# A change to a kernel

A Trainium2 kernel in raw Bass. Each change is traced through the code before it is run; then its result is given, and at the end why.

## The inputs

The reference program's inputs, by name, type and shape:

~~~text
x: float32 [6250, 64]
src: int32 [200000]
dst: int32 [200000]
edge_attr_32: float32 [200000, 32]
edge_type_4: int32 [200000]
L0_gnn_W: float32 [4, 64, 64]
L0_gnn_b: float32 [4, 64]
L0_gnn_w_ih: float32 [192, 64]
L0_gnn_w_hh: float32 [192, 64]
L0_gnn_b_ih: float32 [192]
L0_gnn_b_hh: float32 [192]
L1_gnn_W: float32 [64, 64]
L1_gnn_a: float32 [1, 128]
L3_gnn_u: float32 [16, 1]
L3_gnn_W1: float32 [97, 128]
L3_gnn_b1: float32 [128]
L3_gnn_W2: float32 [128, 64]
L3_gnn_b2: float32 [64]
~~~

## The kernel

This version passes the check below. Parts that the changes do not touch are left out, as marked.

~~~python
import concourse.bass as bass
from concourse import mybir
from contextlib import ExitStack
from itertools import count
F32 = mybir.dt.float32
BF16 = mybir.dt.bfloat16
F16 = mybir.dt.float16
F32R = mybir.dt.float32r
I32 = mybir.dt.int32
U16 = mybir.dt.uint16
U8 = mybir.dt.uint8
ALU = mybir.AluOpType
ACT = mybir.ActivationFunctionType
AX = mybir.AxisListType
P = 128
N = 6250
NB = 49
NP = NB * P
# ... lines 19 to 29 left out
SW = 2048
# ... lines 31 to 37 left out
MARK = 1 << 29
# ... lines 39 to 45 left out
SEG = 256
NSG = SW // SEG
LIVE = -(-E // SW)
NX = -(-LIVE * NSG // P)
# ... lines 50 to 61 left out
LOT = 7
NL = NB // LOT
HALF = 25 * P
SPEC = 24
QW = 1568
# ... lines 67 to 150 left out
TURNS, COMPARED, LAST = handed_over()
def build(nc, x, src, dst, attr, etype, W0, b0, wih, whh, bih, bhh, W1g, a1, u3, W13, b13, W23, b23, out):
# ... lines 153 to 171 left out
    def sb(st, name, shape, dt=F32):
        return st.enter_context(nc.sbuf_tensor(f"{name}_{next(made)}", shape, dt))
    ps_all = top.enter_context(nc.psum_tensor("ps_all", [P, 8 * 512], F32))
    def bank(b, n=1):
        return ps_all[:, b * 512:(b + n) * 512]
    def along(ap, n):
        p, k = ap.shape
        return ap.rearrange("p (k a) -> p k a", a=1).broadcast_to((p, k, n))
    def across(ap, k):
        p, n = ap.shape
        return ap.rearrange("p (a n) -> p a n", a=1).broadcast_to((p, k, n))
# ... lines 183 to 200 left out
    with top:
# ... lines 202 to 212 left out
        key2_d = nc.dram_tensor("key2_d", (P * SW,), I32).ap()
        exF_d = nc.dram_tensor("exF_d", (3, NSG, P), F32).ap()
        exT_d = nc.dram_tensor("exT_d", (XR,), I32).ap()
# ... lines 216 to 221 left out
        ident = sb(top, "ident", [P, P])
        tri = sb(top, "tri", [P, P])
        ones = sb(top, "ones", [P, P])
# ... lines 225 to 227 left out
        endI = sb(top, "endI", [P, NB], I32)
        rowI = sb(top, "rowI", [P, NB], I32)
        cross = sb(top, "cross", [P, NB])
        ex = {n: sb(top, "ex_" + n, [P, NSG]) for n in ("src", "dst", "type", "cnt")}
        X = sb(top, "X", [P, NB, D])
        core = ExitStack()
        G = sb(core, "G", [P, NP])
        with Phase() as ph:
            t = "g_"
            s_ld = sems(ph, *(t + f"piece{k}" for k in range(4)))
            s_cx = sems(ph, t + "compared0", t + "compared1")
            s_pt = sems(ph, t + "keysturned0", t + "keysturned1")
            s_ye = sems(ph, t + "partners0", t + "partners1")
            (s_c, s_z, s_zt, s_in, s_keys, s_v, s_pl, s_ix0, s_ct0, s_ixp, s_ctp, s_ix, s_ct, s_wz, s_xl, s_wl, s_tp, s_wt,
             s_var, s_dev, s_f, s_tr, s_cp, s_zero, s_zx) = sems(ph, *(t + n for n in (
                 "const", "cleared", "zerotile", "edges", "keys", "dve", "nextkeys", "places", "counts", "placesturned",
                 "countsturned", "placed", "counted", "rawclear", "features", "weights", "weightsturned", "weightsset",
# ... lines 245 to 263 left out
            idxT = sb(ph, "idxT", [P, SW], I32)
            cT = sb(ph, "cT", [P, SW], U8)
            one8 = sb(ph, "one8", [P, 1], U8)
            eid = sb(ph, "eid", [P, EC], I32)
# ... lines 268 to 277 left out
            MK = [flat[:, 512 + k * (QW // 4):512 + (k + 1) * (QW // 4)].bitcast(U8) for k in range(2)]
            r32 = flat[:, 4 * GW + 5 * P + NX * D:4 * GW + 5 * P + NX * D + KT * D]
            idxF = idxT[:, :].bitcast(F32)
            tt = [idxF[:, k * GW:(k + 1) * GW] for k in range(2)]
            nn = [idxF[:, (2 + k) * GW:(3 + k) * GW] for k in range(2)]
            Wg = [sb(ph, f"Wg{h}", [P, 4 * D]) for h in range(2)]
            Wt = [sb(ph, f"Wt{h}", [P, KT * D]) for h in range(2)]
            biasB = sb(ph, "biasB", [P, KT * D])
            gb = sb(ph, "gb", [P, 4])
            brow = sb(ph, "brow", [1, 6 * D])
# ... lines 288 to 293 stand in the diff
            i8 = {n: sb(ph, "i_" + n, [P, NSG], I32) for n in ("a", "b", "src", "at", "place", "msg")}
            i1 = {n: sb(ph, "j_" + n, [P, 1], I32) for n in ("a", "b", "to", "spare")}
            exT = sb(ph, "exT", [P, NX], I32)
            edge = sb(ph, "edge", [P, NB], I32)
            below = sb(ph, "below", [P, NB])
            need = sb(ph, "need", [1, NB], I32)
            exC = sb(ph, "exC", [P, NX])
# ... lines 301 to 305 left out
            srcI, dstI, etI, t1, t2 = (slot(k, LC, I32) for k in range(5))
            same, runs = slot(5, SW + 1), slot(6, SW)
# ... lines 308 to 312 left out
            Xb = [R1[:, k * SW:(k + 1) * SW] for k in range(2)]
            yb = R1[:, 2 * SW:2 * SW + 1024]
# ... lines 315 to 320 left out
            accs = bank(0, 7).rearrange("p (b n) -> p b n", b=7)
            psT = bank(7)[:, 0:KT * D]
            psE = [bank(k)[:, 0:KT * D] for k in range(2)]
# ... lines 324 to 326 left out
            def turned(b, h):
                return bank(4 * b + 2 * h, 2)
# ... lines 329 to 334 left out
                    eng.wait_ge(s_us, n - 5)
            def rz_of(st, j):
                if j % 3 < 2:
                    return RZ[j % 3]
                free = ring[:, (PPS * (st + 1) - 2) % 6, :].bitcast(F32)
                return free[:, 0:2 * GW].rearrange("p (k n) -> p k n", k=2)
            def contracted(st, eng):
# ... lines 342 to 347 stand in the diff
                pool.memset(ones[:, :], 1.0).then_inc(s_z, 1)
                pool.iota(iota[:, :], [[1, P]], base=0, channel_multiplier=0,
                          allow_small_or_imprecise_dtypes=True).then_inc(s_c, 1)
                pool.iota(six[:, :], [[1, 1]], base=0, channel_multiplier=1,
                          allow_small_or_imprecise_dtypes=True).then_inc(s_c, 1)
                pool.wait_ge(s_z, 2)
                pool.affine_select(out=ident[:, :], in_=ident[:, :], compare_op=ALU.not_equal, fill=1.0, base=0,
                                   pattern=[[-1, P]], channel_multiplier=1).then_inc(s_c, 1)
                pool.affine_select(out=tri[:, :], in_=ones[:, :], compare_op=ALU.is_gt, fill=0.0, base=0,
                                   pattern=[[1, P]], channel_multiplier=-1).then_inc(s_c, 1)
                pool.iota(idxT[:, :], [[1, SW]], base=0, channel_multiplier=SW).then_inc(s_c, 1)
# ... lines 359 to 362 left out
                def extra_placed():
                    pool.wait_ge(s_exo, 1)
                    pool.wait_ge(s_zx, 16 * 4)
                    for j in range(NSG):
                        pool.indirect_dma_start(ext_d, bass.IndirectOffsetOnAxis(i8["place"][:, j:j + 1], 0),
                                                one8[:, :], None).then_inc(s_xs, 16)
                def gathered(st):
                    if st == 0:
                        pool.wait_ge(s_ext, 32)
                    n = NB * (st + 1)
                    for k in range(3):
                        pool.wait_ge(s_td[k], 16 * ((n + 2 - k) // 3))
# ... lines 375 to 385 stand in the diff
                    col = a * P + g
                    pool.indirect_dma_start(mat_d, bass.IndirectOffsetOnAxis(idxT[:, col:col + 1], 0),
                                            cT[:, col:col + 1], None).then_inc(s_sc[g % 8], 16)
                    if k == EXTRA_GROUP * GC:
                        extra_placed()
                        gathered(0)
                last = NGC - 1
                pool.wait_ge(s_sc[last % 8], sum(16 * (min(NCOL, (x + 1) * GC) - x * GC) for x in range(last % 8, NGC, 8)))
                pool.sem_inc(s_done, 1)
# ... lines 395 to 399 left out
                for n in range(NS):
# ... lines 401 to 411 left out
                    if 0 <= j < NSG:
# ... lines 413 to 430 left out
                pool.wait_ge(s_cw, 32 * NSG)
            @block.sync
            def _(sp):
                cut = 112
                for tile, a in ((srcI, src), (dstI, dst), (etI, etype)):
                    for lo, hi in ((0, cut), (cut, LP)):
                        sp.dma_start(tile[lo:hi, :], a[lo * LC:hi * LC].rearrange("(p c) -> p c", c=LC)).then_inc(s_in, 16)
# ... lines 438 to 443 left out
                for k in range(4):
                    lo, hi = k * 2 * NP, min((k + 1) * 2 * NP, NX * NP)
                    sp.dma_start(wide[:, lo:hi], z8[:, 0:hi - lo]).then_inc(s_zx, 16)
# ... lines 447 to 451 left out
                for st in range(STEPS):
                    for c in walk(st):
# ... lines 454 to 458 left out
                        for k in range(pieces(c)):
# ... lines 460 to 462 left out
                            if st == 0 and c == NB and k == 0:
                                sp.wait_ge(s_xs, 16 * NSG)
# ... lines 465 to 478 left out
            def _(pe):
                def sorting(n):
                    for t in range(ROUNDS):
                        for h in range(2):
                            at, cur = TURNS[t][h]
                            pe.wait_ge(s_cx[n], at)
                            to = turned(t % 2, h)
                            for a in range(8):
                                col = (8 * h + a) * P
                                mm = pe.transpose(to[:, a * P:(a + 1) * P], Xb[cur][:, col:col + P], ident[:, :])
# ... lines 489 to 501 stand in the diff
                    pe.transpose(psw[:, k, :], raw8[:, k, :], ident[:, :])
                pe.matmul(bank(6)[0:1, 64:64 + NB], ones[:, 0:1], below[:, :], start=True, stop=True)
                one = ones[0:1, 0:1]
                for rows in (slice(0, D), slice(D, 2 * D)):
                    for c, parts in enumerate(((0, 3), (1, 4), (2,), (5,))):
                        for n, r in enumerate(parts):
                            mm = pe.matmul(bank(6)[rows, c:c + 1], brow[:, r * D:(r + 1) * D], one, start=n == 0,
# ... lines 509 to 511 left out
                pst = [bank(2 + 2 * k, 2).rearrange("p (k m) -> p k m", k=8) for k in range(2)]
                for i in range(NL):
                    if i >= 2:
                        pe.wait_ge(s_cp, i - 1)
                    for k in range(LOT):
                        mm = pe.transpose(pst[i % 2][:, k, :], S[:, i * LOT + k, :], ident[:, :])
# ... lines 518 to 521 left out
                def product(c, to):
                    at = slice(c * P, (c + 1) * P)
# ... lines 524 to 528 left out
                def pair(n, lhsT, j, first):
                    for h in range(2):
                        mm = pe.matmul(accs[h * D:(h + 1) * D, j, 0:GW], lhsT,
                                       ring[:, n % 6, h * HQ + j * GW:h * HQ + (j + 1) * GW], start=first, stop=True,
# ... lines 533 to 559 left out
                def gates(st):
                    for j in range(NG):
# ... lines 562 to 569 left out
                        for k in range(4):
                            for h in range(2):
                                rows = slice(D, P) if h == 0 else slice(0, D)
                                mm = pe.matmul(bank(4 * (j % 2) + k)[rows, 0:GW], Wg[h][:, k * D:(k + 1) * D],
# ... lines 574 to 599 left out
            def _(act):
                def sorting(n):
                    for t in range(ROUNDS):
                        k = 12 + t // 2
                        for h in range(2):
                            act.wait_ge(s_pt[n], 2 * t + h + 1)
                            v, y = turned(t % 2, h), yb[:, h * 512:(h + 1) * 512]
                            if t % 2 == 0 and k < LEVELS:
# ... lines 608 to 610 left out
                                act.activation(y[:, :, 0, :], v[:, :, 0, 1, :], ACT.Copy, scale=-1.0)
                                act.activation(y[:, :, 1, :], v[:, :, 1, 1, :], ACT.Copy).then_inc(s_ye[n], 1)
                            else:
                                v = v.rearrange("p (o t d) -> p o t d", t=2, d=D)
                                y = y.rearrange("p (o d) -> p o d", d=D)
                                act.activation(y, v[:, :, 1, :], ACT.Copy,
# ... lines 617 to 624 left out
                        (raw8[:, 4, D:2 * D], W0v[0:P, :]), (raw8[:, 5, D:2 * D], W0v[P:2 * P, :]),
                        (raw8[:, 6, 0:D], W0v[0:P, :]), (raw8[:, 7, 0:D], W0v[P:2 * P, :]),
                        (brow[:, 0:3 * D], bih.rearrange("(a n) -> a n", a=1)),
                        (brow[:, 3 * D:6 * D], bhh.rearrange("(a n) -> a n", a=1))):
                    act.dma_start(dst_ap, src_ap).then_inc(s_wl, 16)
                act.dma_start(biasB[:, :], b0.rearrange("(a k) h -> a (k h)", a=1).broadcast_to((P, KT * D))).then_inc(s_xl, 16)
                act.wait_ge(s_keys, 1)
# ... lines 632 to 641 stand in the diff
                    act.dma_start(exF_d[k, :, :].rearrange("j p -> p j"), ex[n][:, :],
                                  allow_slow_non_contiguous=True).then_inc(s_exl, 16)
                act.dma_start(exT_d[0:live].rearrange("(j p) -> p j", p=LIVE), i8["msg"][0:LIVE, :],
                              allow_slow_non_contiguous=True).then_inc(s_exl, 16)
                act.dma_start(exC_d[0:live].rearrange("(j p) -> p j", p=LIVE), ex["cnt"][0:LIVE, :],
                              allow_slow_non_contiguous=True).then_inc(s_exl, 16)
                act.dma_start(exT_d[live:XR].rearrange("(p a) -> p a", a=1), e1["now"][0:over, :].bitcast(I32),
                              allow_slow_non_contiguous=True).then_inc(s_exl, 16)
                act.dma_start(exC_d[live:XR].rearrange("(p a) -> p a", a=1), e1["now"][0:over, :],
                              allow_slow_non_contiguous=True).then_inc(s_exl, 16)
                act.dma_start(csum_d[NP * NP:NP * NP + P, :], e1["now"][:, :]).then_inc(s_exl, 16)
                act.wait_ge(s_exl, 16 * 8)
                act.dma_start(exT[:, :], exT_d.rearrange("(g r) -> r g", r=P), allow_slow_non_contiguous=True).then_inc(s_ext, 16)
                act.dma_start(exC[:, :], exC_d.rearrange("(g r) -> r g", r=P), allow_slow_non_contiguous=True).then_inc(s_ext, 16)
                norm_act(act, lnT, s_var, s_dev)
                for i in range(NL):
                    act.wait_ge(s_tr, i + 1)
                    ps = bank(2 + 2 * (i % 2), 2)[:, 0:LOT * P]
                    lo, hi = i * LOT * P, (i + 1) * LOT * P
                    mid = min(max(HQ, lo), hi)
                    for rows, a, b in ((slice(D, P), lo, mid), (slice(0, D), mid, hi)):
                        if b > a:
                            cp = act.activation(G[rows, a:b], ps[rows, a - lo:b - lo], ACT.Copy)
                    cp.then_inc(s_cp, 1)
                sorting(1)
                act.wait_ge(s_cx[1], COMPARED)
                act.dma_start(key2_d.rearrange("(p c) -> p c", p=P), Xb[LAST].bitcast(I32)).then_inc(s_k2o, 16)
# ... lines 669 to 671 left out
                act.dma_start(srcK[1:P, 0:1], srcK[0:P - 1, EC:EC + 1], allow_slow_non_contiguous=True).then_inc(s_k2s, 16)
# ... lines 673 to 678 left out
                def upto(last):
                    nonlocal converted
                    while converted <= last:
                        n = converted
                        if WIDENED[n][0] == "act":
# ... lines 684 to 686 left out
                            act.activation(to[:, 0, :], two[:, 0, :], ACT.Copy)
                            act.activation(to[:, 1, :], two[:, 1, :], ACT.Copy).then_inc(s_cva, 1)
                        converted += 1
                def sums_out(c, lo, hi):
                    for o in range(lo, hi):
                        n = c * NQ + o
                        own, to = all4[:, o * QW:(o + 1) * QW], MK[o % 2] if c < NB - 1 else MKlast
# ... lines 694 to 701 left out
                        act.activation(to, own, ACT.Sign).then_inc(s_mk, 1)
# ... lines 703 to 715 left out
                def stored(n):
# ... lines 717 to 725 left out
                    if part == 0 and j < NSG:
                        if j:
                            act.wait_ge(s_cv, j)
                        act.dma_start(exB, exF_d[:, j, :].rearrange("(a k) n -> a k n", a=1).broadcast_to((P, 3, P))).then_inc(s_exb, 16)
                def grown(st):
# ... lines 731 to 734 left out
                    for j in range(NG):
                        act.activation(G[0:D, j * GW:(j + 1) * GW], accs[0:D, j, 0:GW], ACT.Copy).then_inc(s_eva, 1)
                    def sigmoids(j):
# ... lines 738 to 740 left out
                        for k in range(2):
                            sg = act.activation(rz_of(st, j)[:, k, :], bank(4 * (j % 2) + k)[:, 0:GW], ACT.Sigmoid,
# ... lines 743 to 776 left out
            def _(dve):
                link = Chain(dve, s_v)
                def sorting(n):
                    done, at, cur = 0, [0, 0], [0, 0]
                    def half(buf, h):
                        return Xb[buf][:, h * 1024:(h + 1) * 1024]
                    def ended(ins, halves):
                        nonlocal done
                        done += 1
                        ins.then_inc(s_cx[n], 1)
                        for h in halves:
                            at[h], cur[h] = done, 1 - cur[h]
                    def ready(h):
                        if at[h]:
                            dve.wait_ge(s_cx[n], at[h])
# ... lines 792 to 810 left out
                    def whole_stage():
                        for h in range(2):
                            ready(h)
                        a, b = (Xb[k].rearrange("p (t d) -> p t d", t=2) for k in (cur[0], 1 - cur[0]))
# ... lines 815 to 862 left out
                    assert done == COMPARED and cur == [LAST, LAST]
                    dve.wait_ge(s_cx[n], COMPARED)
                def odd_negated():
                    odd = Xb[0].rearrange("p (c t) -> p c t", t=2)[:, :, 1]
                    link(dve.tensor_scalar(odd, odd, -1.0, None, ALU.mult))
                dve.memset(zt, 0.0).then_inc(s_zt, 1)
                link(dve.memset(Xb[0], PAD))
# ... lines 870 to 874 left out
                link(dve.memset(nx[:, :], -1.0))
                dve.wait_ge(s_c, 5)
                link(dve.tensor_scalar(idxT[:, :], idxT[:, :], TRASH | MARK, None, ALU.bitwise_or))
                link(dve.tensor_copy(i1["a"][:, :], six[:, :]))
                link(dve.tensor_scalar(i1["b"][:, :], i1["a"][:, :], 1, None, ALU.bitwise_and))
# ... lines 880 to 883 left out
                link(dve.tensor_scalar(edge[:, :], iota[:, 0:NB], float(CB), float(CB), ALU.mult, ALU.add))
                link(dve.tensor_scalar(edge[:, :], edge[:, :], 16, MARK, ALU.logical_shift_left, ALU.bitwise_or))
                v = slice(0, LP)
                dve.wait_ge(s_in, 96)
                link(dve.tensor_scalar(t1[v, :], srcI[v, :], 1, None, ALU.bitwise_and))
                link(dve.tensor_scalar(srcI[v, :], srcI[v, :], 1, None, ALU.arith_shift_right))
                link(dve.scalar_tensor_tensor(srcI[v, :], t1[v, :], float(HQ), srcI[v, :], ALU.mult, ALU.add))
                link(dve.scalar_tensor_tensor(t1[v, :], etI[v, :], float(NP), dstI[v, :], ALU.mult, ALU.add))
                link(dve.tensor_scalar(t2[v, :], t1[v, :], 9, None, ALU.arith_shift_right))
                dve.tensor_scalar(t1[v, :], t1[v, :], 511, MARK, ALU.bitwise_and, ALU.bitwise_or)
                link(dve.scalar_tensor_tensor(t2[v, :], srcI[v, :], float(CB), t2[v, :], ALU.mult, ALU.add))
                link(dve.tensor_scalar(t2[v, :], t2[v, :], 9, None, ALU.logical_shift_left))
                link(dve.tensor_tensor(Xb[0].bitcast(I32)[v, 0:LC], t1[v, :], t2[v, :], ALU.bitwise_or))
# ... lines 897 to 924 stand in the diff
                dve.tensor_scalar(i["a"], keyI, 9, None, ALU.logical_shift_right)
                link(dve.tensor_scalar(i["b"], keyI, 511, None, ALU.bitwise_and))
                link(dve.tensor_scalar(i["a"], i["a"], (1 << 19) - 1, None, ALU.bitwise_and))
                link(dve.tensor_scalar(e["ok"], ex["cnt"][:, :], 0.0, None, ALU.is_gt))
                dve.tensor_copy(e["hi"], i["a"])
                link(dve.tensor_copy(e["lo"], i["b"]))
                dve.tensor_tensor(e["hi"], e["hi"], e["ok"], ALU.mult)
                link(dve.tensor_tensor(e["lo"], e["lo"], e["ok"], ALU.mult))
                link(dve.tensor_scalar(i["a"], e["hi"], 1.0 / CB, None, ALU.mult))
                link(dve.tensor_copy(e["q"], i["a"]))
                link(dve.scalar_tensor_tensor(e["r"], e["q"], -float(CB), e["hi"], ALU.mult, ALU.add))
                dve.tensor_scalar(e["a"], e["r"], 0.0, None, ALU.is_lt)
                link(dve.tensor_scalar(e["b"], e["r"], float(CB), None, ALU.is_ge))
                link(dve.tensor_tensor(e["q"], e["q"], e["a"], ALU.subtract))
                link(dve.tensor_tensor(ex["src"][:, :], e["q"], e["b"], ALU.add))
                link(dve.scalar_tensor_tensor(e["r"], ex["src"][:, :], -float(CB), e["hi"], ALU.mult, ALU.add))
                link(dve.scalar_tensor_tensor(e["r"], e["r"], 512.0, e["lo"], ALU.mult, ALU.add))
                link(dve.tensor_scalar(ex["type"][:, :], e["r"], float(NP), None, ALU.is_ge))
                for k in range(2, KT):
                    link(dve.tensor_scalar(e["a"], e["r"], float(k * NP), None, ALU.is_ge))
                    link(dve.tensor_tensor(ex["type"][:, :], ex["type"][:, :], e["a"], ALU.add))
                link(dve.scalar_tensor_tensor(ex["dst"][:, :], ex["type"][:, :], -float(NP), e["r"], ALU.mult, ALU.add))
                dve.tensor_copy(i["src"], ex["src"][:, :])
                link(dve.tensor_copy(i["b"], ex["dst"][:, :]))
                link(dve.tensor_scalar(i["a"], i["b"], 1, None, ALU.bitwise_and))
                link(dve.tensor_scalar(i["b"], i["b"], 1, None, ALU.arith_shift_right))
                link(dve.scalar_tensor_tensor(i["b"], i["a"], float(HQ), i["b"], ALU.mult, ALU.add))
                link(dve.tensor_scalar(i["a"], i["b"], 7, None, ALU.arith_shift_right))
                dve.tensor_scalar(i["b"], i["b"], P - 1, None, ALU.bitwise_and)
                link(dve.scalar_tensor_tensor(i["at"], i["src"], float(NB), i["a"], ALU.mult, ALU.add))
                link(dve.tensor_scalar(i["at"], i["at"], 7, None, ALU.logical_shift_left))
                link(dve.tensor_tensor(i["at"], i["at"], i["b"], ALU.bitwise_or))
                dve.scalar_tensor_tensor(i["msg"], ex["src"][:, :], float(KT), ex["type"][:, :], ALU.mult, ALU.add)
                dve.tensor_scalar(e["a"], iota[:, 0:NSG], float(LIVE), six[:, 0:1], ALU.mult, ALU.add)
                link(dve.tensor_scalar(e["b"], iota[:, 0:NSG], float(P), six[:, 0:1], ALU.mult, ALU.add))
                link(dve.scalar_tensor_tensor(e["a"], e["a"], float(NP), ex["dst"][:, :], ALU.mult, ALU.add))
                link(dve.tensor_scalar(e["b"], e["b"], float(APART), float(XR * NP), ALU.mult, ALU.add))
                link(dve.tensor_tensor(e["a"], e["a"], e["b"], ALU.subtract))
                link(dve.tensor_tensor(e["a"], e["a"], e["ok"], ALU.mult))
# ... lines 964 to 970 stand in the diff
                dve.sem_inc(s_f, 1)
                dve.wait_ge(s_tp, 1)
                psw = bank(0, 2).rearrange("p (k m) -> p k m", k=8)
                for h in range(2):
                    dve.tensor_copy(Wg[h][:, :].rearrange("p (k m) -> p k m", k=2), psw[:, 2 * h:2 * h + 2, :])
                    dve.tensor_scalar(Wt[h][:, :].rearrange("p (k m) -> p k m", k=2), psw[:, 4 + 2 * h:6 + 2 * h, :], UNIT, None, ALU.mult)
                dve.tensor_scalar(need[:, :], bank(6)[0:1, 64:64 + NB], 1.0, None, ALU.max)
                link(dve.tensor_copy(gb[:, :], bank(6)[:, 0:4]))
                dve.sem_inc(s_wt, 1)
                link(dve.tensor_scalar(biasB[:, :], biasB[:, :], UNIT, None, ALU.mult))
                link(dve.memset(Xb[0], PAD))
                link(dve.tensor_scalar(t1[v, :], srcI[v, :], float(OFF), None, ALU.add))
                link(dve.tensor_scalar(t1[v, :], t1[v, :], SIZE_BITS, None, ALU.logical_shift_left))
                dve.wait_ge(s_c, 6)
                link(dve.tensor_tensor(Xb[0].bitcast(I32)[v, 0:LC], t1[v, :], etI[v, :], ALU.bitwise_or))
                odd_negated()
                sorting(1)
                spare = slot(0, EC, I32)
# ... lines 989 to 991 left out
                link(dve.tensor_scalar(eid[:, :], eid[:, :], (1 << SIZE_BITS) - 1, None, ALU.bitwise_and))
                link(dve.tensor_scalar(eid[:, :], eid[:, :], float(E - 1), None, ALU.min))
                dve.sem_inc(s_eid, 1)
                dve.sem_inc(s_k2, 1)
# ... lines 996 to 998 left out
                link(dve.tensor_tensor(whole[:, :], srcK[:, EC:EC + 1], srcK[:, 0:1], ALU.is_equal))
                converted = 0
                def upto(last):
                    nonlocal converted
                    while converted <= last:
                        n = converted
                        if WIDENED[n][0] == "dve":
                            widen_ready(dve, n)
                            two, to = raw[:, n % 4, :].bitcast(U16), ring[:, n % 6, :].bitcast(U16)
                            for lo, hi in ((0, QW), (QW, HQ)):
                                dve.tensor_scalar(to[:, lo:hi], two[:, lo:hi], 255, None, ALU.bitwise_and)
                                sh = dve.tensor_scalar(to[:, HQ + lo:HQ + hi], two[:, lo:hi], 8, None, ALU.logical_shift_right)
                            sh.then_inc(s_cvd, 1)
                        converted += 1
                def message(st, c):
                    b = NB * st + c
                    to, own = T3[b % 3], t32[:, b % 3, :]
                    r3, t3 = (z.rearrange("p (k m) -> p k m", k=KT) for z in (r32, own))
# ... lines 1017 to 1021 left out
                    dve.tensor_tensor(own, psT, biasB[:, :], ALU.add).then_inc(s_tc, 1)
# ... lines 1023 to 1036 left out
                def added(c):
# ... lines 1038 to 1041 left out
                    parts = [slice(o * QW // 2, (o + 1) * QW // 2) for o in range(2 * NQ)]
# ... lines 1043 to 1055 left out
                    dve.sem_inc(s_base, 1)
                    if c == NB - 1:
                        return
                    for o in range(NQ):
# ... lines 1060 to 1062 left out
                        for h in range(4):
                            at = slice(o * QW + h * sumW, o * QW + (h + 1) * sumW)
# ... lines 1065 to 1088 left out
                def scanned(n, q):
                    own = slab[n % 2]
                    if q == 0:
                        dve.wait_ge(s_at[n % 2], 16 * SLAB * (n // 2 + 1))
                        link(dve.tensor_tensor(keep[:, :], srcK[:, n * SLAB + 1:(n + 1) * SLAB + 1], srcK[:, n * SLAB:(n + 1) * SLAB],
                                               ALU.is_equal))
                        link(dve.tensor_scalar(keepM[:, :], keep[:, :], 2.0, 1.0, ALU.mult, ALU.subtract))
                        link(dve.tensor_scalar(keepM[:, :], keepM[:, :], BIG, None, ALU.mult))
                    for f in range(q * FA // 2, (q + 1) * FA // 2):
                        dve.tensor_tensor_scan(own[:, :, FA + f], keepM[:, :], own[:, :, f], state[:, FA + f:FA + f + 1],
                                               ALU.min, ALU.max)
                        sc = dve.tensor_tensor_scan(own[:, :, f], keep[:, :], own[:, :, f], state[:, f:f + 1], ALU.mult, ALU.add)
                    if q == 1:
                        link(sc)
                        link(dve.tensor_copy(state[:, :], own[:, SLAB - 1, :]))
                        dve.sem_inc(s_su, 1)
                        j, part = divmod(n, 2)
                        if part == 1 and j < NSG:
                            fixed(j)
                def fixed(j):
                    one = {n: a[:, :] for n, a in e1.items()}
                    own = {n: a[:, j:j + 1] for n, a in ex.items()}
                    dve.wait_ge(s_exb, 16 * (j + 1))
                    dve.wait_ge(s_cg, 16 * (j + 1))
                    dve.tensor_copy(i1["to"][:, :], i1["spare"][:, :])
                    link(dve.tensor_scalar(eq, exB[:, 0, :], own["src"], None, ALU.is_equal))
                    link(dve.scalar_tensor_tensor(eq2, exB[:, 1, :], own["dst"], eq, ALU.is_equal, ALU.mult))
# ... lines 1116 to 1118 left out
                    link(dve.scalar_tensor_tensor(eq2, iota[:, :], six[:, 0:1], eq, ALU.is_lt, ALU.mult,
                                                  accum_out=one["first"]))
                    dve.tensor_scalar(one["a"], one["first"], 0.0, None, ALU.is_equal)
                    link(dve.tensor_scalar(one["b"], own["cnt"], 0.0, None, ALU.is_gt))
# ... lines 1123 to 1125 left out
                    dve.sem_inc(s_cv, 1)
                def grown(st):
# ... lines 1128 to 1138 left out
                    def after(j):
# ... lines 1140 to 1148 left out
                        dve.sem_inc(s_h, 1)
# ... lines 1150 to 1179 left out
        with Phase() as ph:
# ... lines 1181 to 1199 left out
            def _(pe):
# ... lines 1201 to 1206 left out
                pe.matmul(psn[:, 128:128 + NB], ones[:, :], cn_src[:, :], start=True, stop=True).then_inc(s_pre, 1)
# ... lines 1208 to 1214 left out
            def _(dve):
# ... lines 1216 to 1218 left out
                dve.sem_inc(s_c, 1)
# ... lines 1220 to 1229 left out
                dve.sem_inc(s_hot, 1)
                dve.wait_ge(s_pe, 1)
                link(dve.tensor_tensor(cn_src[:, :], psn[:, 0:NB], cn_src[:, :], ALU.add))
                dve.sem_inc(s_hot, 1)
                dve.wait_ge(s_ld, 16 * 5)
                for g in range(13):
                    lo, hi = g * 4, min(g * 4 + 4, NB)
# ... lines 1237 to 1262 left out
        with ExitStack() as late:
            H = sb(late, "H", [P, NB, D])
            a_s = sb(late, "a_s", [P, 2, NB])
            with Phase() as ph:
# ... lines 1267 to 1270 left out
                S = sb(ph, "S", [P, NB, 2 * D])
# ... lines 1272 to 1307 left out
                def _(pe):
                    pe.wait_ge(s_tail, 1)
                    pe.transpose(pc[0:2 * FA, 0:P], state[:, :], ident[:, :])
                    pe.transpose(pc[0:2 * FA, P:2 * P], contE[:, :], ident[:, :]).then_inc(s_turn, 1)
                    pe.wait_ge(s_ld, 32)
                    pe.transpose(psw[:, 0:P], raw[:, :], ident[:, :])
                    pe.matmul(psw[:, 128:128 + 2 * D], ones[0:1, :], ar[:, :], start=True, stop=True).then_inc(s_tp, 1)
                    pe.wait_ge(s_w, 1)
                    pe.wait_ge(s_in, 1)
                    for i in range(NL):
# ... lines 1318 to 1328 left out
                        if i == 1:
                            pe.wait_ge(s_rows, 1)
                            pe.transpose(pc[:, 2 * P:2 * P + 2 * FA], carryR[:, 0:P],
                                         ident[0:2 * FA, 0:2 * FA]).then_inc(s_back, 1)
                    pe.wait_ge(s_dt, 1)
                    pe.transpose(psw[0:NB, 0:P], a_s[:, 1, :], ident[:, :]).then_inc(s_row, 1)
                @block.scalar
                def _(act):
                    norm_act(act, tiles, s_var, s_dev)
                    for i in range(NL):
# ... lines 1339 to 1341 left out
                        act.activation(stT[:, i % 2, :, :], pst[i % 2][:, 0:LOT, :], ACT.Copy).then_inc(s_c, 1)
                @block.vector
                def _(dve):
                    link = Chain(dve, s_v)
                    dve.tensor_copy(contE[:, :], whole[:, 0:1].broadcast_to((P, 2 * FA))).then_inc(s_tail, 1)
                    norm_dve(dve, link, X[:, :, :], S[:, :, D:2 * D], tiles, s_var, s_dev)
                    dve.sem_inc(s_in, 1)
# ... lines 1349 to 1361 left out
                    dve.sem_inc(s_rows, 1)
# ... lines 1363 to 1373 left out
                    dve.sem_inc(s_dt, 1)
# ... lines 1375 to 1381 left out
                    dve.sem_inc(s_cut, 1)
# ... lines 1383 to 1414 left out
            with Phase() as ph:
# ... lines 1416 to 1418 left out
                (s_rd, s_one, s_clr, s_v, s_b, s_r, s_u, s_e, s_pr, s_hd, s_mm, s_m, s_x, s_o, s_tn, s_on, s_lk, s_last) = sems(
# ... lines 1420 to 1452 left out
                def _(sp):
                    sp.dma_start(ad[:, :], dot_d.rearrange("(a n) -> a n", a=1).broadcast_to((P, NP))).then_inc(s_rd, 16)
# ... lines 1455 to 1465 left out
                    for s in range(NB):
                        if s + 2 < NB:
                            sp.wait_ge(s_b, s + 1)
# ... lines 1469 to 1472 left out
                def _(dve):
# ... lines 1474 to 1483 left out
                    def largest(s):
# ... lines 1485 to 1492 left out
                        dve.scalar_tensor_tensor(bias[s % 2][:, :], a_s[:, 0, s:s + 1], 0.2, lk[:, :], ALU.mult,
                                                 ALU.add).then_inc(s_b, 1)
# ... lines 1495 to 1521 left out
                def _(act):
                    def positive(n):
                        s, k = divmod(n, NU)
                        if k == 0:
                            act.wait_ge(s_b, s + 1)
# ... lines 1527 to 1552 left out
                def _(pe):
# ... lines 1554 to 1556 left out
                    pe.matmul(bank(7), ones3[0:3, :], ad3[0:3, 0:512], start=True, stop=True).then_inc(s_clr, 1)
# ... lines 1558 to 1581 left out
            with Phase() as ph:
# ... lines 1583 to 1652 left out
                def _(sp):
                    for u, (h, kind, s) in enumerate(units):
# ... lines 1655 to 1659 left out
                        else:
                            hi = min((h + 1) * HALF, NP)
                            sp.dma_start(C[u % NC][:, 0:hi - h * HALF], base_d[s * P:(s + 1) * P, h * HALF:hi]).then_inc(s_ld[u % NC], 16)
# ... lines 1663 to 1672 left out
                def _(dve):
# ... lines 1674 to 1687 left out
                    def nodes_in(g, lo, v):
# ... lines 1689 to 1692 left out
                        dve.sem_inc(s_on, 1)
                    norm_dve(dve, link, X[:, :, :], F[:, :, :], tiles, s_var, s_dev)
                    dve.sem_inc(s_fd, 1)
# ... lines 1696 to 1699 left out
                    for i in range(len(units)):
# ... lines 1701 to 1704 left out
                        elif i == 9:
                            dve.wait_ge(s_bt, 1)
                            dve.tensor_copy(b1c[:, :], psm[:, 0:1])
                            dve.tensor_copy(b2b[:, :], psm[:, 8:8 + D]).then_inc(s_b, 1)
                            dve.wait_ge(s_b, 1)
# ... lines 1710 to 1739 left out
                        elif i == NU + 7:
                            link(dve.tensor_tensor(sg[:, :, 2 * FA:K3], sg[:, :, 0:FA], along(rc[:, :], FA), ALU.mult))
                            dve.sem_inc(s_f3, 1)
# ... lines 1743 to 1747 left out
                        if part == 2 and 0 <= n < NM:
# ... lines 1749 to 1751 left out
                            if n == 6:
                                dve.wait_ge(s_x, n + 1)
                                dve.sem_inc(s_sum, 1)
# ... lines 1755 to 1758 left out
                    dve.sem_inc(s_sum, 1)
                @block.scalar
                def _(act):
                    act.dma_start(exI[:, :], exT_d.rearrange("(g r) -> r g", r=P), allow_slow_non_contiguous=True).then_inc(s_exl, 16)
                    act.dma_start(exN[:, :], exC_d.rearrange("(g r) -> r g", r=P), allow_slow_non_contiguous=True).then_inc(s_exl, 16)
                    norm_act(act, tiles, s_var, s_dev)
                    def widen(u):
# ... lines 1766 to 1772 left out
                        if kind == "block":
                            n = sum(k for _, k in BANKS[h])
                            act.activation(to[:, 0:n].bitcast(F32R), C[u % NC][:, 0:n].bitcast(U16), ACT.Copy).then_inc(s_wa, 1)
                            return
                        two = C[u % NC][:, :].bitcast(U8)[:, 0:NP].rearrange("p (n t) -> p t n", t=2)
                        if h == 0:
                            act.activation(to[:, 0:HQ].bitcast(F32R), two[:, 0, :], ACT.Copy)
                            act.activation(to[:, HQ:HALF].bitcast(F32R), two[:, 1, 0:HALF - HQ], ACT.Copy).then_inc(s_wa, 1)
                        else:
                            act.activation(to[:, 0:NP - HALF].bitcast(F32R), two[:, 1, HALF - HQ:HQ], ACT.Copy).then_inc(s_wa, 1)
# ... lines 1783 to 1786 left out
                    for i in range(len(units)):
                        widen(i + AHEAD)
                        if i == NU - 1:
                            act.wait_ge(s_us, NU)
                            for j in (0, 2, 4, 6):
                                at, n = BANKS[0][j]
                                act.activation(O[:, at:at + n], accs[:, j, 0:n], ACT.Copy).then_inc(s_c, 1)
                        n, part = divmod(i - FROM, 3)
                        if 0 <= n < NM and part == 0:
                            act.wait_ge(s_t, n + 1)
                            act.activation(stT[:, 0:many(n), :], wide[0:K3, 0:many(n), :], ACT.Copy).then_inc(s_c, 1)
# ... lines 1798 to 1801 left out
                    for j in range(6):
                        at, n = BANKS[1][j]
                        act.activation(O[:, at:at + n], accs[:, j, 0:n], ACT.Copy).then_inc(s_c, 1)
                @block.tensor
                def _(pe):
# ... lines 1807 to 1835 left out
                    for u, (h, kind, s) in enumerate(units):
                        if u == SOON:
                            pe.wait_ge(s_f, 2)
                        if u == 8:
# ... lines 1840 to 1842 left out
                            pe.matmul(psm[:, 8:8 + D], ones[0:1, :], b2r[:, :], start=True, stop=True).then_inc(s_bt, 1)
# ... lines 1844 to 1858 left out
                        if 0 <= g < 7:
                            if g == 0:
                                pe.wait_ge(s_c, 4)
                                pe.wait_ge(s_b, 1)
# ... lines 1863 to 1886 left out
~~~

## The check

Each version is built for the chip and then run in the instruction-level simulator with its race detector on. The run must end, and the outputs must be finite and agree with the reference within bounds. A version can fail by a data race, a semaphore race, a deadlock, NaN or inf, wrong values, a read of memory that it has not written, or a refusal by the build. The simulator fills memory that was never written with NaN and refuses most reads of bytes that still belong to an earlier tile.

## Change 1, to the kernel above

~~~diff
--- before.py
+++ after.py
@@ -288,6 +288,7 @@
             small = [sb(ph, n, [P, NB]) for n in ("m1", "v1", "sd")]
             nx = sb(ph, "nx", [P, 1])
             six = sb(ph, "six", [P, 1])
+            first = sb(ph, "first", [P, 1])
             sgn = sb(ph, "sgn", [P, 2])
             e8 = {n: sb(ph, "e_" + n, [P, NSG]) for n in ("key", "dead", "full", "lo", "hi", "q", "r", "a", "b", "ok")}
             e1 = {n: sb(ph, "e_" + n, [P, 1]) for n in ("a", "b", "raw", "first", "sum", "now")}
@@ -342,6 +343,10 @@
                 eng.wait_ge(s_us, PPS * (st + 1))
             def block_of(st, c):
                 return BPS * (st - 1) + c
+            def placed_in(j):
+                return bank(j % 4)[:, j // 4 * SEG:(j // 4 + 1) * SEG]
+            def counted_in(j):
+                return bank(4 + j % 4)[:, j // 4 * SEG:(j // 4 + 1) * SEG]
             @block.gpsimd
             def _(pool):
                 pool.memset(ident[:, :], 0.0).then_inc(s_z, 1)
@@ -375,11 +380,12 @@
                     for g in range(NX):
                         pool.indirect_dma_start(te[:, g, :], None, msg_d,
                                                 bass.IndirectOffsetOnAxis(exT[:, g:g + 1], 0)).then_inc(s_te, 16)
-                pool.wait_ge(s_ix, 1)
-                pool.wait_ge(s_ct, 1)
                 pool.wait_ge(s_zero, 16 * NB * 2)
                 for k in range(NCOL):
                     g, a = divmod(k, GC)
+                    if g == 0 and a % 2 == 0:
+                        pool.wait_ge(s_ix, a // 2 + 1)
+                        pool.wait_ge(s_ct, a // 2 + 1)
                     if a == GC // 2 and g:
                         pool.wait_ge(s_sc[(g - 1) % 8], 16 * GC * ((g - 1) // 8 + 1))
                         pool.sem_inc(s_done, 1)
@@ -489,13 +495,17 @@
                             mm.then_inc(s_pt[n], 1)
                 pe.wait_ge(s_c, 5)
                 sorting(0)
-                for b, tile, s_a, s_b in ((0, Xb[LAST], s_ix0, s_ixp), (1, runs, s_ct0, s_ctp)):
-                    pe.wait_ge(s_a, 1)
-                    for a in range(16):
-                        mm = pe.transpose(bank(4 * b, 4)[:, a * P:(a + 1) * P], tile[:, a * P:(a + 1) * P], ident[:, :])
-                    mm.then_inc(s_b, 1)
-                pe.wait_ge(s_ix, 1)
-                pe.wait_ge(s_ct, 1)
+                for j in range(NSG):
+                    pe.wait_ge(s_ix0, j + 1)
+                    if j >= 4:
+                        pe.wait_ge(s_ix, j - 3)
+                        pe.wait_ge(s_ct, j - 3)
+                    for to, tile, s_b in ((placed_in(j), Xb[LAST], s_ixp), (counted_in(j), runs, s_ctp)):
+                        for a in range(2):
+                            mm = pe.transpose(to[:, a * P:(a + 1) * P], tile[:, j * SEG + a * P:j * SEG + (a + 1) * P], ident[:, :])
+                        mm.then_inc(s_b, 1)
+                pe.wait_ge(s_ix, NSG)
+                pe.wait_ge(s_ct, NSG)
                 pe.wait_ge(s_wl, 16 * 14)
                 psw = bank(0, 2).rearrange("p (k m) -> p k m", k=8)
                 for k in range(8):
@@ -632,10 +642,11 @@
                 for tile, rows in node_rows(Xin, x):
                     act.dma_start(tile, rows).then_inc(s_xl, 16)
                 sorting(0)
-                act.wait_ge(s_cx[0], COMPARED)
-                act.dma_start(nx[0:P - 1, :], Xb[LAST][1:P, 0:1], allow_slow_non_contiguous=True).then_inc(s_pl, 16)
-                act.wait_ge(s_ctp, 1)
-                act.activation(cT[:, :], bank(4, 4), ACT.Copy).then_inc(s_ct, 1)
+                act.wait_ge(s_ct0, 1)
+                act.dma_start(nx[0:P - 1, :], first[1:P, :], allow_slow_non_contiguous=True).then_inc(s_pl, 16)
+                for j in range(NSG):
+                    act.wait_ge(s_ctp, j + 1)
+                    act.activation(cT[:, j * SEG:(j + 1) * SEG], counted_in(j), ACT.Copy).then_inc(s_ct, 1)
                 act.wait_ge(s_exo, 1)
                 live, over = LIVE * NSG, XR - LIVE * NSG
                 for k, n in enumerate(("src", "dst", "cnt")):
@@ -897,28 +908,37 @@
                 dve.sem_inc(s_keys, 1)
                 odd_negated()
                 sorting(0)
-                K, other = Xb[LAST], Xb[1 - LAST]
+                K = Xb[LAST]
                 def ends(tile, at=SEG - 1):
                     return tile[:, 0:SW].rearrange("p (j s) -> p j s", s=SEG)[:, :, at]
                 e = {n: a[:, :] for n, a in e8.items()}
+                dve.tensor_copy(first[:, :], K[:, 0:1]).then_inc(s_ct0, 1)
                 dve.tensor_scalar(below[:, :], edge[:, :].bitcast(F32), K[:, 0:1], None, ALU.is_gt)
                 link(dve.tensor_tensor(same[:, 1:SW], K[:, 1:SW], K[:, 0:SW - 1], ALU.is_equal))
-                dve.wait_ge(s_pl, 16)
-                link(dve.tensor_tensor(same[:, SW:SW + 1], K[:, SW - 1:SW], nx[:, :], ALU.is_equal))
-                dve.tensor_copy(e["key"], ends(K))
-                link(dve.tensor_copy(other, same[:, 1:SW + 1]))
-                link(dve.memset(ends(same, 0), 0.0))
-                link(dve.tensor_tensor_scan(runs, same[:, 0:SW], ones[:, 0:1].broadcast_to((P, SW)), 0.0, ALU.mult, ALU.add))
-                dve.sem_inc(s_ct0, 1)
-                link(dve.tensor_scalar(e["full"], ends(runs), float(SEG), None, ALU.is_ge))
-                link(dve.tensor_tensor(e["dead"], ends(other), e["full"], ALU.max))
-                link(dve.tensor_copy(ends(other), e["dead"]))
-                link(dve.copy_predicated(K, other.bitcast(I32), idxT[:, :].bitcast(F32)))
-                dve.sem_inc(s_ix0, 1)
+                link(dve.tensor_copy(e["key"], ends(K)))
+                def placed(j):
+                    dve.wait_ge(s_ixp, j + 1)
+                    dve.tensor_scalar(idxT[:, j * SEG:(j + 1) * SEG], placed_in(j).bitcast(I32), MARK - 1, None,
+                                      ALU.bitwise_and).then_inc(s_ix, 1)
+                for j in range(NSG):
+                    lo, hi = j * SEG, (j + 1) * SEG
+                    own = slice(j, j + 1)
+                    if j == NSG - 1:
+                        dve.wait_ge(s_pl, 16)
+                        dve.tensor_tensor(same[:, SW:SW + 1], e["key"][:, own], nx[:, :], ALU.is_equal)
+                    link(dve.memset(same[:, lo:lo + 1], 0.0))
+                    link(dve.tensor_tensor_scan(runs[:, lo:hi], same[:, lo:hi], ones[:, 0:1].broadcast_to((P, SEG)), 0.0,
+                                                ALU.mult, ALU.add))
+                    link(dve.tensor_scalar(e["full"][:, own], runs[:, hi - 1:hi], float(SEG), None, ALU.is_ge))
+                    link(dve.tensor_tensor(e["dead"][:, own], same[:, hi:hi + 1], e["full"][:, own], ALU.max))
+                    link(dve.tensor_copy(same[:, hi:hi + 1], e["dead"][:, own]))
+                    link(dve.copy_predicated(K[:, lo:hi], same[:, lo + 1:hi + 1].bitcast(I32), idxT[:, lo:hi].bitcast(F32)))
+                    dve.sem_inc(s_ix0, 1)
+                    if j:
+                        placed(j - 1)
+                placed(NSG - 1)
                 dve.tensor_tensor(ex["cnt"][:, :], ends(runs), e["dead"], ALU.mult)
                 link(dve.tensor_scalar(e["ok"], e["key"], 1e30, None, ALU.is_lt))
-                dve.wait_ge(s_ixp, 1)
-                dve.tensor_scalar(idxT[:, :], bank(0, 4).bitcast(I32), MARK - 1, None, ALU.bitwise_and).then_inc(s_ix, 1)
                 i = {n: a[:, :] for n, a in i8.items()}
                 keyI = e["key"].bitcast(I32)
                 link(dve.tensor_tensor(ex["cnt"][:, :], ex["cnt"][:, :], e["ok"], ALU.mult))
@@ -964,7 +984,7 @@
                 link(dve.tensor_tensor(i["place"], e["a"], e["b"], ALU.add))
                 dve.sem_inc(s_exo, 1)
                 dve.wait_ge(s_xl, 16 * 6)
-                dve.wait_ge(s_ctp, 1)
+                dve.wait_ge(s_ctp, NSG)
                 feat = S[:, :, D:2 * D]
                 norm_dve(dve, link, Xin, feat, lnT, s_var, s_dev)
                 link(dve.tensor_copy(S[:, :, 0:D], feat))
~~~

### Trace

1. The diff, in order.
 - New SBUF tile `first` [P, 1] fp32.
 - Helpers `placed_in(j)` (bank j%4) and `counted_in(j)` (bank 4+j%4), each at columns 256·(j//4).
 - GpSimd: waits for `s_ix`, `s_ct` move into the scatter loop.
 - TensorE: two whole-tile transposes become NSG = 8 slices of 256 columns; waits on `s_ix0`, `s_ix`, `s_ct`; increments on `s_ixp`, `s_ctp`.
 - ScalarE: the `nx` DMA reads `first` after `s_ct0`; `cT` is filled in 8 copies.
 - VectorE: masks, scans and predicated copies per slice; `placed(j)` lags by one; `other` disappears.
 - VectorE: the later `s_ctp` threshold becomes NSG.

2. `first` and `nx`. `dve.tensor_copy(first[:, :], K[:, 0:1]).then_inc(s_ct0, 1)` stands right after `sorting(0)`, whose tail waits `s_cx[n], COMPARED`, so `K` is complete. The increment is on the engine instruction. ScalarE waits `s_ct0, 1`, then the DMA moves rows 1..127 into `nx` rows 0..126. Row 127 keeps the -1.0 from the earlier linked memset. Is the dropped `s_cx[0]` wait missed? `s_ct0` can only fire after that same threshold, so the order is kept. VectorE reads `nx` after `s_pl` 16, the DMA's full count; the Trainium skill's page on DMA says only the full 16 means all data landed. All bytes of `first` are written before the DMA.

3. The mask values. `same[:, c]` for c = 1..2047 comes from unmodified `K`, and that write is linked. `e["key"]` is then copied and linked before any predicated write to `K`.
 - j = 0: `same[:, 0]` is set to 0; the scan reads 0..255; `full` tests `runs[:, 255]`; `dead` is the max of the original `same[:, 256]` and `full`; it is stored in `same[:, 256]`; the mask is 1..256 for `K` 0..255.
 - j = 1: the memset clears `same[:, 256]`. Does this destroy a needed value? The predicated copy of j = 0 was linked and has consumed it. The scan then starts from 0 at 256.
 - j = 7: `same[:, 2048]` comes from `e["key"][:, 7:8]`, the old `K[:, 2047]`, against `nx`. It is read by `dead`, three linked instructions later.
 The old code took `other` from `same[:, 1:SW+1]` before zeroing the starts, so each mask element and each run equals the old one. The unlinked comparison at j = 7 is followed by a linked memset on the same queue, whose completion the next instruction waits for in queue order.

4. Predicate operands. `K[:, lo:hi]`, the mask slice bitcast to I32 and `idxT[:, lo:hi].bitcast(F32)` are all 256 four-byte elements. Starting at `lo + 1` keeps 4-byte alignment given an fp32 slot. The definition of `slot` is left out, but fp32 comparison results were scanned from it and `same` takes no dtype argument, as `runs` does not. All inputs start at partition 0, so no different-quadrant pair arises.

5. `idxT` rewritten in place. `placed(j-1)` writes columns (j-1)·256..j·256. Could a later predicated copy read these as its source? Slice j has just read j·256 onwards, and later slices read higher columns only. For `placed(0)`, called in trip j = 1, slice 0 was already linked. The final slice is written by `placed(7)` after its own predicated copy.

6. TensorE reading while VectorE proceeds. `sem_inc(s_ix0, 1)` is sequencer-side; the instruction before it is linked, so completion has been waited for. At `s_ix0` = j+1 both `K` slice j and `runs` slice j are final. VectorE meanwhile writes slice j+1 of each, disjoint columns. After the loop, `ends(runs)` only reads. The later overwriting through `S` follows `s_ctp` NSG, and `placed(7)` has waited `s_ixp` 8. Both SBUF sources are therefore fully read by TensorE before reuse.

7. PSUM banks. Trips:
 - j = 0: banks 0 and 4, columns 0..255.
 - j = 3: banks 3 and 7.
 - j = 4: banks 0 and 4, columns 256..511, after `s_ix` ≥ 1 and `s_ct` ≥ 1, when the VectorE and ScalarE reads of slice 0 are complete.
 - j = 7: banks 3 and 7, after both reach 4.
 Disjoint columns alone would not avoid a collision, since the Trainium skill's PSUM page makes it bank × quadrant; the waits of j-3 cover exactly the previous tenant of the bank. Can VectorE still be reading bank 0 for slice 4 when TensorE returns there? No slice 8 exists; the next use is `psw` at banks 0 and 1, after `s_ix` 8 and `s_ct` 8. VectorE stays in banks 0..3 and ScalarE in 4..7, so those two never meet.

8. First use after sorting. `turned` occupies all eight banks. ScalarE's reads feed the partners that VectorE compares, and COMPARED precedes `s_ct0` and the first `s_ix0`. The inner compare lines are left out. Slice 0's writes come after `s_ix0` 1, the same producer position as before relative to the sort.

9. Accumulation bits. A transpose in the second half of a bank clears bits, not data, and nothing accumulates across slices. Two 128-column outputs fill 256 fp32 columns inside one bank.

10. Deadlock count. In trip j, VectorE raises `s_ix0` to j+1, then waits `s_ixp` ≥ j. TensorE's trip j-1 needs `s_ix0` ≥ j and, for j-1 ≥ 4, `s_ix` ≥ j-4 and `s_ct` ≥ j-4. VectorE has already issued `s_ix` up to j-1. ScalarE's copy j needs only `s_ctp` j+1. At j = 7 VectorE waits `s_pl`, whose DMA precedes ScalarE's copy loop and needs only `s_ct0`. No cycle follows: `placed(7)` needs `s_ix` 4 and `s_ct` 4 on TensorE, both available.

11. Semaphore ownership. `s_ix`, `s_ix0`, `s_ct0` rise from VectorE only, `s_ct` from ScalarE only, `s_ixp` and `s_ctp` from TensorE only. Every threshold counts one ordered producer, one per slice. A left-out waiter on them cannot be checked.

12. GpSimd. `col = a * P + g` with SW = 2048 requires a in 0..15, so GC is 16. With g = 0: a = 0 and 1 use columns 0 and 128, under `s_ix` 1; a = 8 uses column 1024 in slice 4, under `s_ix` 5; a = 14 and 15 use 1792 and 1920, under 8. `cT` follows `s_ct` identically. From g = 1 on, everything has been awaited. The clearing wait `s_zero` still precedes all scatters. VectorE writes later slices while DMAs read offsets of earlier ones, in other columns.

13. Legality and names. `placed_in(j).bitcast(I32)` is a VectorE read of one PSUM tensor at 4-byte alignment. ScalarE reads PSUM and writes `cT` in SBUF. `pair`'s `first` is its own parameter. SBUF growth is one small column.

14. Weighing. The riskiest new access is TensorE's write to a bank's second half at j ≥ 4 beside the readers of its first half; `pe.wait_ge(s_ix, j - 3)` and `pe.wait_ge(s_ct, j - 3)` close it. The in-place mask and `idxT` reuse also close. No fault is met on the printed lines, and the forecast is a pass, with left-out waiters as the remaining doubt.

Verdict before the run: it passes the check (chance of passing: 88 in 100).

### Result

The version passed the check.

## Why change 1 passed

A near version failed with a data race:

~~~text
RaceCondition: Single-core race (core 0)
WRITE(R1_17) without proper synchronization with prior op READ(R1_17) that updates g_nextkeys to 16, but this WRITE only waited on g_nextkeys >= 0. The prior op is SDMA packets on HWDGE queue of Activation (qActDynamicHW) engines 0 (#20 on engine 0).
Prior Instruction I-49250 : ACT DMACopy wait:S[g_compared0]>=335 out=[dt.float32@nx_38_set:[[1, 127], [1, 1]]] in=[dt.float32@R1_17_set+6272:[[6272, 127], [1, 1]]] queue=qActDynamicHW mode=Copy oob_is_err=True cce_op=AluOpType.bypass single_packet=False ant_dge_precooked=False  update:S[g_nextkeys]+=16
[cut]
~~~

From that version to this one:

~~~diff
--- before.py
+++ after.py
@@ -289,4 +289,5 @@
             nx = sb(ph, "nx", [P, 1])
             six = sb(ph, "six", [P, 1])
+            first = sb(ph, "first", [P, 1])
             sgn = sb(ph, "sgn", [P, 2])
             e8 = {n: sb(ph, "e_" + n, [P, NSG]) for n in ("key", "dead", "full", "lo", "hi", "q", "r", "a", "b", "ok")}
@@ -642,6 +643,6 @@
                     act.dma_start(tile, rows).then_inc(s_xl, 16)
                 sorting(0)
-                act.wait_ge(s_cx[0], COMPARED)
-                act.dma_start(nx[0:P - 1, :], Xb[LAST][1:P, 0:1], allow_slow_non_contiguous=True).then_inc(s_pl, 16)
+                act.wait_ge(s_ct0, 1)
+                act.dma_start(nx[0:P - 1, :], first[1:P, :], allow_slow_non_contiguous=True).then_inc(s_pl, 16)
                 for j in range(NSG):
                     act.wait_ge(s_ctp, j + 1)
@@ -912,4 +913,5 @@
                     return tile[:, 0:SW].rearrange("p (j s) -> p j s", s=SEG)[:, :, at]
                 e = {n: a[:, :] for n, a in e8.items()}
+                dve.tensor_copy(first[:, :], K[:, 0:1]).then_inc(s_ct0, 1)
                 dve.tensor_scalar(below[:, :], edge[:, :].bitcast(F32), K[:, 0:1], None, ALU.is_gt)
                 link(dve.tensor_tensor(same[:, 1:SW], K[:, 1:SW], K[:, 0:SW - 1], ALU.is_equal))
~~~

The easiest place to break is the DMA that fills `nx`. The old code put `dve.wait_ge(s_pl, 16)` ahead of every write to `K`. The change moves that wait into the trip `j == NSG - 1`, while `copy_predicated(K[:, lo:hi], ...)` already overwrites columns 0..255 in trip 0. A DMA still reading column 0 of `K` would then race with it.

The near version did exactly this. Its DMA read `Xb[LAST][1:P, 0:1]`. The message shows the ACT DMA reading `R1_17` from offset 6272 with partition step 6272, that is partition 1, column 0. It says the later WRITE "only waited on g_nextkeys >= 0", and `g_nextkeys` is `s_pl`. The writer is not named; it is likely the first predicated copy.

Here `dve.tensor_copy(first[:, :], K[:, 0:1]).then_inc(s_ct0, 1)` saves the column, and ScalarE waits `s_ct0, 1` before a DMA from `first[1:P, :]`. Nothing printed rewrites `first` in this phase. The late `s_pl` wait now only has to protect the read of `nx`.

The deciding rule, from the message: a write must be ordered after the completion of a DMA's earlier read of the same bytes.

On a chip. No chip run of this version is shown, and a pass in the simulator leaves that open.

The trace in hindsight. The forecast was right. Step 2 decided it by tracing `first`, `s_ct0` and the full 16 of `s_pl`, but it never said that a DMA from `K` would race with the early predicated copies; step 14 put the main risk in PSUM.

Step 11 is false in "Every threshold counts one ordered producer, one per slice": `s_ct0` rises once in total, not eight times. Its conclusion stands.

The remaining counts agree with the code: bank tenants, the `j - 3` waits, the trip-7 dependencies and the GpSimd columns 1024, 1792 and 1920.

Steps 4 (`slot`), 8 (the compare lines) and the `link` claims of steps 3 and 6 rest on left-out lines, as does the place of `S` in step 6. The pass settles the doubts about unseen waiters for the checker.

To carry over. When a whole-tile in-place update is split into slices and a DMA-completion wait moves to a later slice, list what that DMA reads as well as what it writes, and check that no earlier slice overwrites its source.
